# A change to a kernel

A Trainium2 kernel in raw Bass. Each change is traced through the code before it is run; then its result is given, and at the end why.

## The inputs

From the reference program:

~~~python
kernel_name = 'mk_rec_standalone_d1_rec_r8_3a41ec'
~~~

The reference program's inputs, by name, type and shape:

~~~text
r_x: float32 [512, 32, 128]
r_noise: float32 [512, 32, 8]
L0_rec_ln1_w: float32 [128]
L0_rec_ln1_b: float32 [128]
L0_rec_ln2_w: float32 [128]
L0_rec_ln2_b: float32 [128]
L0_rec_Wq: float32 [4, 128, 32]
L0_rec_Wk: float32 [4, 128, 32]
L0_rec_Wv: float32 [4, 128, 32]
L0_rec_Wo: float32 [128, 128]
L0_rec_bo: float32 [128]
L0_rec_Wr: float32 [128, 8]
L0_rec_br: float32 [8]
L0_rec_Wn: float32 [128, 8]
L0_rec_bn: float32 [8]
L0_rec_Wsk: float32 [128, 1]
L0_rec_bsk: float32 [1]
L0_rec_W1: float32 [8, 128, 512]
L0_rec_b1: float32 [8, 512]
L0_rec_W2: float32 [8, 512, 128]
L0_rec_b2: float32 [8, 128]
~~~

## The kernel

This version passes the check below. Parts that the changes do not touch are left out, as marked.

~~~python
from contextlib import ExitStack
import concourse.bass as bass
from concourse import mybir
ALU = mybir.AluOpType
ACT = mybir.ActivationFunctionType
AX = mybir.AxisListType
F32 = mybir.dt.float32
F32R = mybir.dt.float32r
BF16 = mybir.dt.bfloat16
U32 = mybir.dt.uint32
P = 128
EPS = 1e-5
NEG = -1e30
def wait(eng, sem, value):
    if not (isinstance(value, int) and value <= 0):
        eng.wait_ge(sem, value)
def build(nc, x, noise, ln1_w, ln1_b, ln2_w, ln2_b, Wq, Wk, Wv, Wo, bo, Wr, br, Wn, bn, Wsk, bsk,
          W1, b1, W2, b2, out):
    B, T, C = x.shape
    H, _, HS = Wq.shape
    E, _, HF = W1.shape
    K = 2
    N = B * T
    J = 4
    G = J * P
    NG = N // G
    NB = P // T
    CH = HF // P
    MG = K * N // G + E
    ER = N + G
    RW = 132
    LW = 96
    NL = 2 * E + 1
    FAR = 1 << 24
    SCALE = float(C) ** -0.5
# ... lines 36 to 45 left out
    with ctx:
        def sb(name, shape, dt=F32):
            return ctx.enter_context(nc.sbuf_tensor(name, shape, dt))
        def sem(name):
            return ctx.enter_context(nc.semaphore(name))
        ident = sb("ident", [P, P])
        before = sb("before", [P, P], BF16)
# ... lines 53 to 56 left out
        expert_no = sb("expert_no", [P, E])
        wq = sb("wq", [C, H, HS])
        wk = sb("wk", [C, H, HS])
        wv = sb("wv", [C, H, HS])
        wo = sb("wo", [C, C])
        wrouter = sb("wrouter", [C, LW])
        brouter = sb("brouter", [P, NL])
        bo_row = sb("bo_row", [P, C])
        norm1 = sb("norm1", [C, 2])
        norm2 = sb("norm2", [C, 2])
        one = sb("one", [P, 1])
# ... lines 68 to 73 stand in the diff
        var_eps = sb("var_eps", [P, 2, J])
        log_var = sb("log_var", [P, 2, J])
        rstd0 = sb("rstd0", [P, 2, J])
# ... lines 77 to 82 stand in the diff
        qT = sb("qT", [C, G])
        kT = sb("kT", [C, G])
        v_sb = sb("v_sb", [P, 2, J, C])
        sc = sb("sc", [P, H, J, T])
        sc_m = sb("sc_m", [P, H, J, T])
        smax = sb("smax", [P, H, J])
        probs = sb("probs", [P, H, J, T])
        psum_row = sb("psum_row", [P, H, J])
        prec = sb("prec", [P, H, J])
        pn = sb("pn", [P, H, J, T])
        pT = sb("pT", [P, 2, H, J, T])
        oT = sb("oT", [C, J, NB, T])
        nT = sb("nT", [C, G])
        logit = sb("logit", [P, J, NL])
        nabs = sb("nabs", [P, J, E])
        nexp = sb("nexp", [P, J, E])
        nlog = sb("nlog", [P, J, E])
        spl = sb("spl", [P, J, E])
        nsp = sb("nsp", [P, J, E])
        noisy = sb("noisy", [P, J, E])
        top = sb("top", [P, J, 8])
        top_i = sb("top_i", [P, J, 8], U32)
# ... lines 105 to 116 stand in the diff
        token = sb("token", [P, K, J])
        pay = sb("pay", [P, 2, K, J, RW])
        blocks_of = sb("blocks_of", [P, E])
        over = sb("over", [P, E, NG])
        steps512 = sb("steps512", [P, NG])
        below = sb("below", [P, E, E])
# ... lines 123 to 141 left out
        bexp = sb("bexp", [P, 2, CH + 1])
# ... lines 143 to 145 left out
        h32 = sb("h32", [P, 2, G])
        hhi = sb("hhi", [P, CH, G], F32R)
# ... lines 148 to 155 left out
        ps = ctx.enter_context(nc.psum_tensor("ps", [P, 8, 512], F32))
# ... lines 157 to 170 left out
        s_cut_out = sem("cut_out")
        s_bias_out = sem("bias_out")
        s_blank_set = sem("blank_set")
# ... lines 174 to 185 stand in the diff
        s_q_copied = sem("q_copied")
        s_k_made = sem("k_made")
        s_k_copied = sem("k_copied")
        s_v_made = sem("v_made")
        s_v_copied = sem("v_copied")
        s_s_made = sem("s_made")
        s_s_masked = sem("s_masked")
        s_s_max = sem("s_max")
        s_s_less = sem("s_less")
        s_exp_made = sem("exp_made")
        s_p_sum = sem("p_sum")
        s_p_inv = sem("p_inv")
        s_p_norm = sem("p_norm")
        s_pT_made = sem("pT_made")
        s_o_made = sem("o_made")
        s_oT_made = sem("oT_made")
        s_wo_made = sem("wo_made")
        s_x1_made = sem("x1_made")
        s_bo_added = sem("bo_added")
        s_z2T_made = sem("z2T_made")
        s_nT_made = sem("nT_made")
        s_logits_made = sem("logits_made")
# ... lines 208 to 214 stand in the diff
        s_pay_made = sem("pay_made")
        s_word_made = sem("word_made")
# ... lines 217 to 222 stand in the diff
        s_e_in2 = sem("e_in2")
        s_e_in3 = sem("e_in3")
        s_w_in0 = sem("w_in0")
# ... lines 226 to 231 left out
        s_h32_made = sem("h32_made")
        s_h_hi = sem("h_hi")
        s_h_lo = sem("h_lo")
        s_y_made = sem("y_made")
# ... lines 236 to 244 left out
        s_f_in2 = sem("f_in2")
        s_f_in3 = sem("f_in3")
        s_f_half = sem("f_half")
# ... lines 248 to 260 stand in the diff
        pay_u = pay[:].bitcast(U32)
        blank_u = blank[:].bitcast(U32)
        def pair(n, par, per):
            if isinstance(n, int):
                return (n // 2) * per
            return n * (per // 2) - par * (per // 2)
# ... lines 267 to 277 left out
        def tiles(a, n):
            return a[:, bass.ds(n * J, J), :]
        def tile(a, n, j):
            return a[:, bass.ds(n * J + j, 1), :]
# ... lines 282 to 289 left out
        def apart(eng, *waits):
            known = [(q, v if isinstance(v, int) else eng.to_reg(v)) for q, v in waits]
            if not all(isinstance(v, int) for _, v in known):
                eng.wait_ge(s_pool_consts, 1)
            for q, v in known:
                wait(eng, q, v)
        def live(n):
            return not isinstance(n, int) or 0 <= n < NG
        def inner(i, other):
            return not isinstance(i, int) or 0 <= other < MG
        def upto(n):
            return min(n, NG) if isinstance(n, int) else n
        block = ctx.enter_context(nc.Block())
# ... lines 303 to 309 stand in the diff
            sp.dma_start(norm1[:, 0:1], ln1_w.unsqueeze(1)).then_inc(s_consts_in, 16)
            sp.dma_start(norm1[:, 1:2], ln1_b.unsqueeze(1)).then_inc(s_consts_in, 16)
            sp.dma_start(norm2[:, 0:1], ln2_w.unsqueeze(1)).then_inc(s_consts_in, 16)
            sp.dma_start(norm2[:, 1:2], ln2_b.unsqueeze(1)).then_inc(s_consts_in, 16)
# ... lines 314 to 325 left out
            sp.dma_start(noise_sb[:], noise_t).then_inc(s_noise_in, 16)
# ... lines 327 to 329 left out
            with nc.allow_non_contiguous_dma(reason="a few KB of biases"):
                for e in range(E):
                    sp.dma_start(bias_t[:, e, 0:CH], b1[e].rearrange("(k p) -> p k", p=P)).then_inc(s_biases_in, 16)
                    sp.dma_start(bias_t[:, e, CH:CH + 1], b2[e].unsqueeze(1)).then_inc(s_biases_in, 16)
# ... lines 334 to 348 left out
            for q in sent:
                sp.wait_ge(q, SENT * NG // 2)
            def load_block(i, slot):
                row = sp.value_load(rows_at[0:1, bass.ds(i, 1)], min_val=0, max_val=E * ER + (E - 1) * G)
# ... lines 353 to 359 left out
                sp.dma_start(wexp[:, par].bitcast(F32), wsplit[bass.ds(at, P), :]).then_inc(w_in[par], 16)
                sp.dma_start(bexp[:, par], biases[bass.ds(at, P), :]).then_inc(w_in[par], 16)
# ... lines 362 to 364 left out
            def load_results(n, slot):
                apart(sp, (s_f_made, n - 3))
                for k in range(K):
                    sp.dma_start(yin[slot][:, k], results_t[:, k, bass.ds(n * J, J), :]).then_inc(f_in[slot], 16)
# ... lines 369 to 374 left out
        def _(pe):
            def transposes(to, of, ready):
                for j in range(J):
                    m = nc.tensor.transpose(to[:, j * P:(j + 1) * P], of[:, j], ident[:])
                m.then_inc(ready, 1)
            def step(t, par):
                odd = 1 - par
                n = t
                if live(n):
                    apart(pe, (s_k_copied, n + 1),
                              (s_oT_made, n - 1))
                    for j in range(J):
                        for b in range(NB):
                            for h in range(H):
                                at = slice(j * P + b * T, j * P + (b + 1) * T)
                                m = nc.tensor.matmul(ps[b * T:(b + 1) * T, h, j * T:(j + 1) * T],
                                                     qT[h * HS:(h + 1) * HS, at], kT[h * HS:(h + 1) * HS, at],
                                                     start=True, stop=True,
                                                     tile_position=(h * HS, b * T))
# ... lines 394 to 407 stand in the diff
                    nc.tensor.matmul(ps[:, 4, :], wq[:].rearrange("c h s -> c (h s)"), hT[:],
                                     start=True, stop=True).then_inc(s_q_made, 1)
# ... lines 410 to 418 stand in the diff
                        nc.tensor.matmul(rank, before[:], hot_any[:, j, :], start=True, stop=(j == 0))
                        for i in range(j):
                            nc.tensor.matmul(rank, ones[:], hot_any[:, i, :], start=False, stop=(i == j - 1))
                    for j in range(J):
# ... lines 423 to 440 stand in the diff
                    for j in range(J):
                        m = nc.tensor.matmul(ps[:, 5, j * P:(j + 1) * P], hT[:, j * P:(j + 1) * P],
                                             wv[:].rearrange("c h s -> c (h s)"), start=True, stop=True)
                    m.then_inc(s_v_made, 1)
                n = t - 1
                if live(n):
                    pe.wait_ge(s_oT_made, n + 1)
                    wait(pe, s_q_copied, upto(n + 3))
                    for j in range(J):
                        m = nc.tensor.matmul(ps[:, 4, j * P:(j + 1) * P], oT[:, j].rearrange("c b t -> c (b t)"),
                                             wo[:], start=True, stop=True)
                    m.then_inc(s_wo_made, 1)
                n = t - 2
                if live(n):
                    pe.wait_ge(s_nT_made, n + 1)
                    wait(pe, s_route, n * ROUTE)
# ... lines 457 to 459 left out
                    m.then_inc(s_logits_made, 1)
# ... lines 461 to 463 left out
            def rows_in(i, slot):
                pe.wait_ge(e_in[slot], quad(i, slot, 16) + 16)
                wait(pe, s_x32_made, i)
                transposes(ps[:, 5, :], xg[slot][:, :, 0:C], s_xgT_made)
            def rows_out(i):
                wait(pe, s_yT_made, i + 1)
                wait(pe, s_yrow_copied, i)
                transposes(ps[:, 6, :], yT[:].rearrange("c (j p) -> c j p", j=J), s_yrow_made)
            def experts(i, slot):
                par = slot % 2
                pe.wait_ge(s_x_lo, i + 1)
                pe.wait_ge(w_in[par], pair(i, par, 32) + 32)
# ... lines 476 to 482 stand in the diff
                if inner(i, i + 1):
                    rows_in(i + 1, (slot + 1) % 4)
                if inner(i, i - 1):
                    rows_out(i - 1)
                wait(pe, s_yT_made, i)
                for c in range(CH):
                    w_hi = wexp[:, par, HF + c * P:HF + (c + 1) * P]
                    w_lo = wexp[:, par, 3 * HF + c * P:3 * HF + (c + 1) * P]
                    pe.wait_ge(s_h_lo, i * CH + c + 1)
                    nc.tensor.matmul(ps[:, 4, :], w_hi, hhi[:, c], start=(c == 0), stop=False)
                    nc.tensor.matmul(ps[:, 4, :], w_lo, hhi[:, c], start=False, stop=False)
                    m = nc.tensor.matmul(ps[:, 4, :], w_hi, hlo[:, c], start=False, stop=(c == CH - 1))
                m.then_inc(s_y_made, 1)
            pe.wait_ge(s_route, NG * ROUTE)
            pe.wait_ge(s_x1_made, NG)
            pe.wait_ge(s_nT_made, NG)
            rows_in(0, 0)
            blocks(nc.tensor, experts)
# ... lines 501 to 516 stand in the diff
                    nc.scalar.activation(nexp[:], nabs[:], ACT.Exp, scale=-1.0).then_inc(s_noise_exp, 1)
                    act.wait_ge(s_noise_exp, n + 1)
                    nc.scalar.activation(nlog[:], nexp[:], ACT.Ln, bias=one[:]).then_inc(s_noise_log, 1)
                n = t + 1
                if live(n):
                    act.wait_ge(s_z1T_made, n + 1)
                    wait(act, s_v_made, n)
                    nc.scalar.activation(hT[:], ps[:, 4, :], ACT.Identity, bias=norm1[:, 1:2],
# ... lines 525 to 546 stand in the diff
                    wait(act, s_s_made, n)
# ... lines 548 to 572 stand in the diff
                nc.scalar.activation(x32[:], ps[:, 5, :], ACT.Identity, bias=norm2[:, 1:2],
                                     scale=norm2[:, 0:1]).then_inc(s_x32_made, 1)
            def experts(i, slot):
                par = slot % 2
                for c in range(CH):
                    act.wait_ge(s_h_made, i * CH + c + 1)
# ... lines 579 to 584 stand in the diff
                wait(act, s_yrow_made, i)
                nc.scalar.activation(yT[:], ps[:, 4, :], ACT.Identity,
                                     bias=bexp[:, par, CH:CH + 1]).then_inc(s_yT_made, 1)
            affine_rows(0)
            blocks(nc.scalar, experts)
            def store(n, par):
                act.wait_ge(s_f_made, n + 1)
                act.dma_start(out_t[:, bass.ds(n * J, J), :], fin[:, par]).then_inc(f_out[par], 16)
            with nc.scalar.Fori(0, NG - 1, 2) as n:
                store(n, 0)
                store(n + 1, 1)
            for q in f_out:
                act.wait_ge(q, 16 * NG // 2)
# ... lines 598 to 673 stand in the diff
                    ev.tensor_tensor(sc[:], ps[:, 0:H, 0:P].rearrange("p h (j u) -> p h j u", u=T),
                                     causal[:].unsqueeze(1).unsqueeze(1).to_broadcast([P, H, J, T]),
                                     ALU.add).then_inc(s_s_masked, 1)
                    dve.wait_ge(s_s_masked, n + 1)
                    ev.tensor_reduce(smax[:], sc[:], AX.X, ALU.max).then_inc(s_s_max, 1)
                    dve.wait_ge(s_s_max, n + 1)
                    wait(dve, s_exp_made, n)
                    ev.tensor_tensor(sc_m[:], sc[:], smax[:].unsqueeze(3).to_broadcast([P, H, J, T]),
# ... lines 682 to 737 stand in the diff
            dve.wait_ge(s_biases_in, 16 * 4)
            dve.wait_ge(s_noise_in, 16)
            pipeline(nc.vector, step)
            dve.wait_ge(s_route, NG * ROUTE)
            ev.tensor_tensor(count[:], fill[:], region_no[:], ALU.subtract).then_inc(s_table, 1)
            dve.wait_ge(s_table, 1)
            ev.tensor_tensor(over[:], count[:].unsqueeze(2).to_broadcast([P, E, NG]),
                             steps512[:].unsqueeze(1).to_broadcast([P, E, NG]), ALU.is_gt).then_inc(s_table, 1)
            dve.wait_ge(s_table, 2)
            ev.tensor_reduce(blocks_of[:], over[:], AX.X, ALU.add).then_inc(s_table, 1)
            dve.wait_ge(s_table, 3)
            ev.tensor_tensor(ends3[:], below[:], blocks_of[:].unsqueeze(1).to_broadcast([P, E, E]),
                             ALU.mult).then_inc(s_table, 1)
            dve.wait_ge(s_table, 4)
            ev.tensor_reduce(ends[:], ends3[:], AX.X, ALU.add).then_inc(s_table, 1)
            ev.tensor_scalar(jump[:], blocks_of[:], float(-G), float(ER), ALU.mult, ALU.add).then_inc(s_table, 1)
            dve.wait_ge(s_table, 6)
            ev.tensor_tensor(past[:], ends[:].unsqueeze(1).to_broadcast([P, MG, E]),
                             block_no[:].unsqueeze(2).to_broadcast([P, MG, E]), ALU.is_le).then_inc(s_table, 1)
            dve.wait_ge(s_table, 7)
            ev.tensor_tensor(past_jump[:], past[:], jump[:].unsqueeze(1).to_broadcast([P, MG, E]),
                             ALU.mult).then_inc(s_table, 1)
            ev.tensor_reduce(exp_f[:], past[:], AX.X, ALU.add).then_inc(s_table, 1)
            dve.wait_ge(s_table, 9)
            ev.tensor_reduce(row_part[:], past_jump[:], AX.X, ALU.add).then_inc(s_table, 1)
            ev.tensor_scalar(weights_at[:], exp_f[:], float(E - 1), float(P), ALU.min, ALU.mult).then_inc(s_table, 1)
            dve.wait_ge(s_table, 11)
# ... lines 765 to 770 stand in the diff
                ev.tensor_copy(xhi[:, par], x32[:]).then_inc(s_x_hi, 1)
                dve.wait_ge(s_x_hi, i + 1)
                ev.tensor_tensor(xlo[:, par], x32[:], xhi[:, par].bitcast(F32), ALU.subtract).then_inc(s_x_lo, 1)
            def copy_rows(i, slot):
                dve.wait_ge(s_yrow_made, i + 1)
                wait(dve, res_out[slot], quad(i, slot, 16 * J))
                ev.tensor_copy(yrow[slot].rearrange("p j c -> p (j c)"), ps[:, 6, :]).then_inc(s_yrow_copied, 1)
# ... lines 778 to 785 stand in the diff
                    split_rows(i + 1, (slot + 1) % 2)
                if inner(i, i - 1):
                    copy_rows(i - 1, (slot - 1) % 4)
# ... lines 789 to 791 left out
            def combine(n, slot):
                par = slot % 2
                dve.wait_ge(f_in[slot], quad(n, slot, 16 * K) + 16 * K)
# ... lines 795 to 799 left out
                wait(dve, f_out[par], pair(n, par, 16))
# ... lines 801 to 810 left out
        def _(pool):
# ... lines 812 to 828 left out
            g.affine_select(in_batch[:], in_batch[:], pattern=[[-T, NB], [-1, T]], compare_op=ALU.is_ge, fill=NEG,
                            base=0, channel_multiplier=1).then_inc(s_batch_mask, 1)
            pool.wait_ge(s_batch_mask, 1)
            g.affine_select(in_batch[:], in_batch[:], pattern=[[-T, NB], [0, T]], compare_op=ALU.is_ge, fill=0.0,
                            base=0, channel_multiplier=1)
# ... lines 834 to 839 left out
            g.memset(pay[:], 0.0).then_inc(s_pay_zeroed, 1)
            g.memset(blank[:], 0.0).then_inc(s_blank_set, 1)
            pool.wait_ge(s_blank_set, 1)
            g.iota(blank_u[:, :, C:C + 1], [[0, J]], base=FAR, channel_multiplier=0).then_inc(s_blank_word, 1)
# ... lines 844 to 847 left out
            def split_weights(e):
                pool.wait_ge(s_raw_in, 32 * (e + 1))
                wait(pool, s_cut_out, 16 * e)
                g.tensor_copy(wcut[:, 0:2 * HF], wraw[:]).then_inc(s_cut_high, 1)
                pool.wait_ge(s_cut_high, e + 1)
                g.tensor_tensor(wcut[:, 2 * HF:4 * HF], wraw[:], wcut[:, 0:2 * HF].bitcast(F32),
                                ALU.subtract).then_inc(s_cut_low, 1)
# ... lines 855 to 858 left out
            def step(t, par):
                odd = 1 - par
                n = t - 2
                if live(n):
                    apart(pool, (sent[par], pair(n, par, SENT)),
                                (s_token_next, n + 1))
                    g.tensor_copy(pay_u[:, par, :, :, C], token[:]).then_inc(s_word_made, 1)
                    apart(pool, (s_word_made, n + 1))
# ... lines 867 to 878 stand in the diff
                        for j in range(J):
                            g.indirect_dma_start(rows, bass.IndirectOffsetOnAxis(
                                ap=rows_of[:, odd, k * J + j:k * J + j + 1], axis=0),
                                pay[:, odd, k, j, :], None).then_inc(sent[odd], 16)
                if isinstance(t, int):
                    e = t + 2 if t < NG // 2 else t - (NG - 3) + 7
# ... lines 885 to 916 left out
~~~

## The check

Each version is built for the chip and then run in the instruction-level simulator with its race detector on. The run must end, and the outputs must be finite and agree with the reference within bounds. A version can fail by a data race, a semaphore race, a deadlock, NaN or inf, wrong values, a read of memory that it has not written, or a refusal by the build. The simulator fills memory that was never written with NaN and refuses most reads of bytes that still belong to an earlier tile.

## Change 1, to the kernel above

~~~diff
--- before.py
+++ after.py
@@ -68,6 +68,12 @@
         xres = sb("xres", [P, N // P, C])
         noise_sb = sb("noise_sb", [P, N // P, E])
         gates = sb("gates", [P, N // P, K])
+        keep = sb("keep", [P, N // P])
+        gdiff = sb("gdiff", [P, N // P])
+        gexp = sb("gexp", [P, N // P])
+        gden = sb("gden", [P, N // P])
+        gfirst = sb("gfirst", [P, N // P])
+        gsecond = sb("gsecond", [P, N // P])
         fill = sb("fill", [P, E])
         stats = sb("stats", [P, 2, J, 6])
         moments = sb("moments", [P, 2, J, 2])
@@ -77,6 +83,7 @@
         newt_a = sb("newt_a", [P, 2, J])
         newt_b = sb("newt_b", [P, 2, J])
         rstd = sb("rstd", [P, 2, J])
+        shift = sb("shift", [P, 2, J])
         z1 = sb("z1", [P, 2, J, C])
         z2 = sb("z2", [P, 2, J, C])
         hT = sb("hT", [C, G])
@@ -105,12 +112,6 @@
         top_f = sb("top_f", [P, K, J])
         hot = sb("hot", [P, K, J, E])
         hot_any = sb("hot_any", [P, J, E], BF16)
-        gdiff = sb("gdiff", [P, J])
-        gexp = sb("gexp", [P, J])
-        gden = sb("gden", [P, J])
-        gfirst = sb("gfirst", [P, J])
-        gsecond = sb("gsecond", [P, J])
-        keep = sb("keep", [P, J])
         rowno = sb("rowno", [P, J, E])
         rowhot = sb("rowhot", [P, K * J, E])
         rows_of = sb("rows_of", [P, 2, K * J], U32)
@@ -174,12 +175,11 @@
         s_blank_word = sem("blank_word")
         s_blank_out = sem("blank_out")
         s_pay_zeroed = sem("pay_zeroed")
-        s_norm1 = sem("norm1")
-        s_norm1_log = sem("norm1_log")
-        s_norm1_r0 = sem("norm1_r0")
-        s_norm2 = sem("norm2")
-        s_norm2_log = sem("norm2_log")
-        s_norm2_r0 = sem("norm2_r0")
+        s_norm = sem("norm")
+        s_norm_log = sem("norm_log")
+        s_norm_r0 = sem("norm_r0")
+        s_z1 = sem("z1_made")
+        s_z2 = sem("z2_made")
         s_z1T_made = sem("z1T_made")
         s_hT_made = sem("hT_made")
         s_q_made = sem("q_made")
@@ -208,7 +208,6 @@
         s_route = sem("route")
         s_noise_exp = sem("noise_exp")
         s_noise_log = sem("noise_log")
-        s_gate_exp = sem("gate_exp")
         s_rank_made = sem("rank_made")
         s_pay_word = sem("pay_word")
         s_token_next = sem("token_next")
@@ -217,6 +216,8 @@
         s_sent0 = sem("sent0")
         s_sent1 = sem("sent1")
         s_table = sem("table")
+        s_gate_exp = sem("gate_exp")
+        s_gate = sem("gate")
         s_pads_out = sem("pads_out")
         s_e_in0 = sem("e_in0")
         s_e_in1 = sem("e_in1")
@@ -248,13 +249,12 @@
         s_f_made = sem("f_made")
         s_f_out0 = sem("f_out0")
         s_f_out1 = sem("f_out1")
-        norm_step, norm_log, norm_r0 = [s_norm1, s_norm2], [s_norm1_log, s_norm2_log], [s_norm1_r0, s_norm2_r0]
         x_in, sent, w_in = [s_x_in0, s_x_in1], [s_sent0, s_sent1], [s_w_in0, s_w_in1]
         e_in = [s_e_in0, s_e_in1, s_e_in2, s_e_in3]
         res_out = [s_res_out0, s_res_out1, s_res_out2, s_res_out3]
         f_in, f_out = [s_f_in0, s_f_in1, s_f_in2, s_f_in3], [s_f_out0, s_f_out1]
         NORM = 7
-        ROUTE = 21
+        ROUTE = 16
         SENT = 16 * K * J
         CONSTS = 16 * 11
         TABLE = 13
@@ -303,7 +303,7 @@
         @block.sync
         def _(sp):
             def load_x(n, par):
-                apart(sp, (s_norm1, (n - 1) * NORM))
+                apart(sp, (s_z1, n - 1))
                 sp.dma_start(tiles(xres, n), xt[:, bass.ds(n * J, J), :]).then_inc(x_in[par], 16)
             load_x(0, 0)
             load_x(1, 1)
@@ -394,14 +394,9 @@
                     m.then_inc(s_s_made, 1)
                 n = t + 1
                 if live(n):
-                    pe.wait_ge(s_norm1, (n + 1) * NORM)
+                    pe.wait_ge(s_z1, n + 1)
                     wait(pe, s_x1_made, n - 2)
                     transposes(ps[:, 4, :], z1[:, odd], s_z1T_made)
-                n = t - 2
-                if live(n):
-                    pe.wait_ge(s_norm2, (n + 1) * NORM)
-                    wait(pe, s_k_copied, upto(n + 3))
-                    transposes(ps[:, 6, :], z2[:, par], s_z2T_made)
                 n = t + 1
                 if live(n):
                     pe.wait_ge(s_hT_made, n + 1)
@@ -410,9 +405,21 @@
                     wait(pe, s_nT_made, n - 2)
                     nc.tensor.matmul(ps[:, 6, :], wk[:].rearrange("c h s -> c (h s)"), hT[:],
                                      start=True, stop=True).then_inc(s_k_made, 1)
+                n = t - 1
+                if live(n):
+                    apart(pe, (s_pT_made, n + 1),
+                              (s_s_masked, upto(n + 2)))
+                    for j in range(J):
+                        for h in range(H):
+                            for b in range(NB):
+                                m = nc.tensor.matmul(ps[h * HS:(h + 1) * HS, b, P + j * T:P + (j + 1) * T],
+                                                     v_sb[b * T:(b + 1) * T, odd, j, h * HS:(h + 1) * HS],
+                                                     pT[b * T:(b + 1) * T, odd, h, j, :], start=True, stop=True,
+                                                     tile_position=(b * T, h * HS))
+                    m.then_inc(s_o_made, 1)
                 n = t - 3
                 if live(n):
-                    pe.wait_ge(s_route, n * ROUTE + 10)
+                    pe.wait_ge(s_route, n * ROUTE + 12)
                     wait(pe, s_route, n * ROUTE)
                     for j in range(J):
                         rank = ps[:, 7, 384 + j * E:384 + (j + 1) * E]
@@ -423,18 +430,11 @@
                         m = nc.tensor.matmul(ps[:, 7, 416:416 + E], ones[:], hot_any[:, j, :],
                                              start=(j == 0), stop=(j == J - 1))
                     m.then_inc(s_rank_made, 1)
-                n = t - 1
-                if live(n):
-                    apart(pe, (s_pT_made, n + 1),
-                              (s_s_masked, upto(n + 2)))
-                    for j in range(J):
-                        for h in range(H):
-                            for b in range(NB):
-                                m = nc.tensor.matmul(ps[h * HS:(h + 1) * HS, b, P + j * T:P + (j + 1) * T],
-                                                     v_sb[b * T:(b + 1) * T, odd, j, h * HS:(h + 1) * HS],
-                                                     pT[b * T:(b + 1) * T, odd, h, j, :], start=True, stop=True,
-                                                     tile_position=(b * T, h * HS))
-                    m.then_inc(s_o_made, 1)
+                n = t - 2
+                if live(n):
+                    pe.wait_ge(s_z2, n + 1)
+                    wait(pe, s_k_copied, upto(n + 3))
+                    transposes(ps[:, 6, :], z2[:, par], s_z2T_made)
                 n = t + 1
                 if live(n):
                     wait(pe, s_v_copied, n)
@@ -476,7 +476,7 @@
                 for c in range(CH):
                     w_hi = wexp[:, par, c * P:(c + 1) * P]
                     w_lo = wexp[:, par, 2 * HF + c * P:2 * HF + (c + 1) * P]
-                    wait(pe, s_h32_made, (i - 1) * CH + c + 1)
+                    wait(pe, s_h_hi, (i - 1) * CH + c + 1)
                     nc.tensor.matmul(ps[:, c, :], w_hi, xhi[:, par], start=True, stop=False)
                     nc.tensor.matmul(ps[:, c, :], w_hi, xlo[:, par], start=False, stop=False)
                     nc.tensor.matmul(ps[:, c, :], w_lo, xhi[:, par], start=False, stop=True).then_inc(s_h_made, 1)
@@ -501,16 +501,19 @@
             rows_out(MG - 1)
         @block.scalar
         def _(act):
-            def norm_power(w, n):
-                act.wait_ge(norm_step[w], n * NORM + 3)
-                nc.scalar.activation(log_var[:, w], var_eps[:, w], ACT.Ln).then_inc(norm_log[w], 1)
-                act.wait_ge(norm_log[w], n + 1)
-                nc.scalar.activation(rstd0[:, w], log_var[:, w], ACT.Exp, scale=-0.5).then_inc(norm_r0[w], 1)
+            def norm_rows(z, which, n):
+                for j in range(J):
+                    m = nc.scalar.activation(z[:, j:j + 1], tile(xres, n, j), ACT.Identity,
+                                             bias=shift[:, which, j:j + 1], scale=rstd[:, which, j:j + 1])
+                return m
             def step(t, par):
                 odd = 1 - par
-                n = t + 2
-                if live(n):
-                    norm_power(0, n)
+                which = slice(0 if live(t + 2) else 1, 2 if live(t - 2) else 1)
+                if live(t + 2) or live(t - 2):
+                    act.wait_ge(s_norm, (t + 2) * NORM + 3)
+                    nc.scalar.activation(log_var[:, which], var_eps[:, which], ACT.Ln).then_inc(s_norm_log, 1)
+                    act.wait_ge(s_norm_log, t + 3)
+                    nc.scalar.activation(rstd0[:, which], log_var[:, which], ACT.Exp, scale=-0.5).then_inc(s_norm_r0, 1)
                 n = t - 3
                 if live(n):
                     act.wait_ge(s_route, n * ROUTE + 2)
@@ -525,22 +528,14 @@
                                          scale=norm1[:, 0:1]).then_inc(s_hT_made, 1)
                 n = t - 2
                 if live(n):
-                    act.wait_ge(s_z2T_made, n + 1)
-                    wait(act, s_logits_made, n)
-                    nc.scalar.activation(nT[:], ps[:, 6, :], ACT.Identity, bias=norm2[:, 1:2],
-                                         scale=norm2[:, 0:1]).then_inc(s_nT_made, 1)
-                    wait(act, sent[par], pair(n, par, SENT))
-                    nc.scalar.activation(pay[:, par, :, :, 0:C], z2[:, par].unsqueeze(1).to_broadcast([P, K, J, C]),
-                                         ACT.Copy).then_inc(s_pay_made, 1)
-                n = t
-                if live(n):
-                    act.wait_ge(s_s_less, n + 1)
-                    wait(act, s_p_norm, n)
-                    nc.scalar.activation(probs[:], sc_m[:], ACT.Exp, scale=SCALE).then_inc(s_exp_made, 1)
-                n = t - 3
-                if live(n):
-                    act.wait_ge(s_route, n * ROUTE + 11)
-                    nc.scalar.activation(gexp[:], gdiff[:], ACT.Exp).then_inc(s_gate_exp, 1)
+                    act.wait_ge(s_norm, (t + 3) * NORM)
+                    wait(act, s_z2T_made, n - 1)
+                    norm_rows(z2[:, par], 1, n).then_inc(s_z2, 1)
+                n = t + 2
+                if live(n):
+                    act.wait_ge(s_norm, (t + 3) * NORM)
+                    wait(act, s_z1T_made, n - 1)
+                    norm_rows(z1[:, par], 0, n).then_inc(s_z1, 1)
                 n = t + 1
                 if live(n):
                     act.wait_ge(s_q_made, n + 1)
@@ -548,25 +543,40 @@
                     nc.scalar.activation(qT[:], ps[:, 4, :], ACT.Copy).then_inc(s_q_copied, 1)
                     act.wait_ge(s_k_made, n + 1)
                     nc.scalar.activation(kT[:], ps[:, 6, :], ACT.Copy).then_inc(s_k_copied, 1)
+                n = t
+                if live(n):
+                    act.wait_ge(s_s_less, n + 1)
+                    wait(act, s_p_norm, n)
+                    nc.scalar.activation(probs[:], sc_m[:], ACT.Exp, scale=SCALE).then_inc(s_exp_made, 1)
                 n = t - 1
                 if live(n):
                     act.wait_ge(s_o_made, n + 1)
                     wait(act, s_wo_made, n)
                     nc.scalar.activation(oT[:], ps[:, 0:NB, P:2 * P].rearrange("c b (j t) -> c j b t", t=T),
                                          ACT.Copy).then_inc(s_oT_made, 1)
+                n = t - 2
+                if live(n):
+                    act.wait_ge(s_z2T_made, n + 1)
+                    wait(act, s_logits_made, n)
+                    nc.scalar.activation(nT[:], ps[:, 6, :], ACT.Identity, bias=norm2[:, 1:2],
+                                         scale=norm2[:, 0:1]).then_inc(s_nT_made, 1)
                 n = t + 1
                 if live(n):
                     act.wait_ge(s_v_made, n + 1)
                     wait(act, s_o_made, n - 1)
                     nc.scalar.activation(v_sb[:, odd].rearrange("p j c -> p (j c)"), ps[:, 5, :],
                                          ACT.Copy).then_inc(s_v_copied, 1)
-                n = t - 1
-                if live(n):
-                    norm_power(1, n)
+                n = t - 2
+                if live(n):
+                    wait(act, sent[par], pair(n, par, SENT))
+                    nc.scalar.activation(pay[:, par, :, :, 0:C], z2[:, par].unsqueeze(1).to_broadcast([P, K, J, C]),
+                                         ACT.Copy).then_inc(s_pay_made, 1)
             nc.scalar.preload_act_table_set("natural_log_exp_and_others")
             act.wait_ge(s_consts_in, CONSTS)
             act.wait_ge(s_pool_consts, 1)
             pipeline(nc.scalar, step)
+            act.wait_ge(s_route, NG * ROUTE)
+            nc.scalar.activation(gexp[:], gdiff[:], ACT.Exp).then_inc(s_gate_exp, 1)
             def affine_rows(i):
                 act.wait_ge(s_xgT_made, i + 1)
                 wait(act, s_x_lo, i)
@@ -579,6 +589,10 @@
                     wait(act, s_h_lo, i * CH + c - 1)
                     nc.scalar.activation(h32[:, c % 2], ps[:, c, :], ACT.Relu,
                                          bias=bexp[:, par, c:c + 1]).then_inc(s_h32_made, 1)
+                    if c == 0:
+                        wait(act, s_y_made, i)
+                    nc.scalar.activation(hhi[:, c], ps[:, c, :], ACT.Relu,
+                                         bias=bexp[:, par, c:c + 1]).then_inc(s_h_hi, 1)
                 if inner(i, i + 1):
                     affine_rows(i + 1)
                 act.wait_ge(s_y_made, i + 1)
@@ -598,76 +612,60 @@
         @block.vector
         def _(dve):
             ev = nc.vector
-            def norm_stats(w, n):
-                for j in range(J):
-                    m = ev.bn_stats(stats[:, w, j:j + 1], tile(xres, n, j))
-                m.then_inc(norm_step[w], 1)
-                apart(dve, (norm_step[w], n * NORM + 1))
-                for j in range(J):
-                    m = ev.bn_aggr(moments[:, w, j], stats[:, w, j])
-                m.then_inc(norm_step[w], 1)
-                dve.wait_ge(norm_step[w], n * NORM + 2)
-                ev.tensor_scalar(var_eps[:, w], moments[:, w, :, 1], EPS, None, ALU.add).then_inc(norm_step[w], 1)
-            def norm_rows(w, n, z):
-                dve.wait_ge(norm_r0[w], n + 1)
-                ev.tensor_tensor(newt_a[:, w], rstd0[:, w], rstd0[:, w], ALU.mult).then_inc(norm_step[w], 1)
-                dve.wait_ge(norm_step[w], n * NORM + 4)
-                ev.scalar_tensor_tensor(newt_b[:, w], newt_a[:, w], -0.5, var_eps[:, w], ALU.mult,
-                                        ALU.mult).then_inc(norm_step[w], 1)
-                dve.wait_ge(norm_step[w], n * NORM + 5)
-                ev.scalar_tensor_tensor(rstd[:, w], newt_b[:, w], 1.5, rstd0[:, w], ALU.add,
-                                        ALU.mult).then_inc(norm_step[w], 1)
-                dve.wait_ge(norm_step[w], n * NORM + 6)
-                for j in range(J):
-                    m = ev.tensor_scalar(z[:, j:j + 1], tile(xres, n, j), moments[:, w, j, 0:1], rstd[:, w, j:j + 1],
-                                         ALU.subtract, ALU.mult)
-                m.then_inc(norm_step[w], 1)
             def step(t, par):
                 odd = 1 - par
-                n = t + 2
-                if live(n):
-                    apart(dve, (x_in[par], pair(n, par, 16) + 16))
-                    norm_stats(0, n)
+                norms = [(w, n) for w, n in ((1, t - 2), (0, t + 2)) if live(n)]
+                which = slice(0 if live(t + 2) else 1, 2 if live(t - 2) else 1)
+                base = (t + 2) * NORM
+                n = t - 2
+                if live(n):
+                    dve.wait_ge(s_wo_made, n + 1)
+                    dve.wait_ge(s_bo_added, n + 1)
+                    ev.tensor_tensor(tiles(xres, n), ps[:, 4, :].rearrange("p (j c) -> p j c", j=J), tiles(xres, n),
+                                     ALU.add).then_inc(s_x1_made, 1)
+                if norms:
+                    if live(t + 2):
+                        apart(dve, (x_in[par], pair(t + 2, par, 16) + 16))
+                        wait(dve, s_z1, t + 2)
+                    for w, n in norms[::-1]:
+                        if w == 1:
+                            apart(dve, (s_x1_made, n + 1))
+                            wait(dve, s_z2, n)
+                        for j in range(J):
+                            m = ev.bn_stats(stats[:, w, j:j + 1], tile(xres, n, j))
+                    m.then_inc(s_norm, 1)
+                    apart(dve, (s_norm, base + 1))
+                    for w, n in norms:
+                        for j in range(J):
+                            m = ev.bn_aggr(moments[:, w, j], stats[:, w, j])
+                    m.then_inc(s_norm, 1)
                 n = t - 3
                 if live(n):
                     dve.wait_ge(s_logits_made, n + 1)
                     ev.tensor_tensor(logit[:], ps[:, 7, 0:J * LW].rearrange("p (j l) -> p j l", j=J)[:, :, 0:NL],
                                      brouter[:].unsqueeze(1).to_broadcast([P, J, NL]), ALU.add).then_inc(s_route, 1)
+                if norms:
+                    dve.wait_ge(s_norm, base + 2)
+                    ev.tensor_scalar(var_eps[:, which], moments[:, which, :, 1], EPS, None, ALU.add).then_inc(s_norm, 1)
+                n = t - 3
+                if live(n):
                     dve.wait_ge(s_route, n * ROUTE + 1)
                     zn = logit[:, :, E:2 * E]
                     ev.scalar_tensor_tensor(nabs[:], zn, -1.0, zn, ALU.mult, ALU.max).then_inc(s_route, 1)
-                n = t + 2
-                if live(n):
-                    wait(dve, s_z1T_made, n - 1)
-                    norm_rows(0, n, z1[:, par])
-                n = t - 3
-                if live(n):
-                    zn = logit[:, :, E:2 * E]
-                    dve.wait_ge(s_noise_log, n + 1)
-                    ev.scalar_tensor_tensor(spl[:], zn, 0.0, nlog[:], ALU.max, ALU.add).then_inc(s_route, 1)
-                    dve.wait_ge(s_route, n * ROUTE + 3)
-                    ev.tensor_tensor(nsp[:], spl[:], tiles(noise_sb, n), ALU.mult).then_inc(s_route, 1)
-                    dve.wait_ge(s_route, n * ROUTE + 4)
-                    ev.tensor_tensor(noisy[:], nsp[:], logit[:, :, 0:E], ALU.add).then_inc(s_route, 1)
-                    apart(dve, (s_route, n * ROUTE + 5))
-                    for j in range(J):
-                        m = ev.max(top[:, j], noisy[:, j])
-                    m.then_inc(s_route, 1)
-                    apart(dve, (s_route, n * ROUTE + 6))
-                    for j in range(J):
-                        m = ev.max_index(top_i[:, j], top[:, j], noisy[:, j])
-                    m.then_inc(s_route, 1)
-                    dve.wait_ge(s_route, n * ROUTE + 7)
-                    ev.tensor_copy(top_f[:], top_i[:, :, 0:K].rearrange("p j k -> p k j")).then_inc(s_route, 1)
-                    dve.wait_ge(s_route, n * ROUTE + 8)
-                    ev.tensor_tensor(hot[:].rearrange("p k j e -> p (k j) e"),
-                                     top_f[:].rearrange("p k j -> p (k j)").unsqueeze(2).to_broadcast([P, K * J, E]),
-                                     expert_no[:].unsqueeze(1).to_broadcast([P, K * J, E]),
-                                     ALU.is_equal).then_inc(s_route, 1)
-                    dve.wait_ge(s_route, n * ROUTE + 9)
-                    wait(dve, s_rank_made, n)
-                    ev.tensor_tensor(hot_any[:], hot[:, 0], hot[:, 1], ALU.add).then_inc(s_route, 1)
-                    ev.tensor_tensor(gdiff[:], top[:, :, 1], top[:, :, 0], ALU.subtract).then_inc(s_route, 1)
+                    ev.tensor_scalar(keep[:, bass.ds(n * J, J)], logit[:, :, 2 * E], 0.0, None,
+                                     ALU.is_le).then_inc(s_route, 1)
+                if norms:
+                    dve.wait_ge(s_norm_r0, t + 3)
+                    ev.tensor_tensor(newt_a[:, which], rstd0[:, which], rstd0[:, which], ALU.mult).then_inc(s_norm, 1)
+                    dve.wait_ge(s_norm, base + 4)
+                    ev.scalar_tensor_tensor(newt_b[:, which], newt_a[:, which], -0.5, var_eps[:, which], ALU.mult,
+                                            ALU.mult).then_inc(s_norm, 1)
+                    dve.wait_ge(s_norm, base + 5)
+                    ev.scalar_tensor_tensor(rstd[:, which], newt_b[:, which], 1.5, rstd0[:, which], ALU.add,
+                                            ALU.mult).then_inc(s_norm, 1)
+                    dve.wait_ge(s_norm, base + 6)
+                    ev.scalar_tensor_tensor(shift[:, which], moments[:, which, :, 0], -1.0, rstd[:, which], ALU.mult,
+                                            ALU.mult).then_inc(s_norm, 1)
                 n = t
                 if live(n):
                     dve.wait_ge(s_s_made, n + 1)
@@ -682,56 +680,60 @@
                                      ALU.subtract).then_inc(s_s_less, 1)
                 n = t - 3
                 if live(n):
-                    ev.tensor_scalar(keep[:], logit[:, :, 2 * E], 0.0, None, ALU.is_le).then_inc(s_route, 1)
-                    dve.wait_ge(s_gate_exp, n + 1)
-                    ev.tensor_scalar(gden[:], gexp[:], 1.0, None, ALU.add).then_inc(s_route, 1)
-                    dve.wait_ge(s_route, n * ROUTE + 13)
-                    ev.reciprocal(gfirst[:], gden[:]).then_inc(s_route, 1)
-                    dve.wait_ge(s_route, n * ROUTE + 14)
-                    ev.tensor_tensor(tiles(gates, n)[:, :, 0:1], gfirst[:].unsqueeze(2), keep[:].unsqueeze(2),
-                                     ALU.mult).then_inc(s_route, 1)
-                    ev.tensor_tensor(gsecond[:], gexp[:], gfirst[:], ALU.mult).then_inc(s_route, 1)
-                    dve.wait_ge(s_route, n * ROUTE + 16)
-                    ev.tensor_tensor(tiles(gates, n)[:, :, 1:2], gsecond[:].unsqueeze(2), keep[:].unsqueeze(2),
-                                     ALU.mult).then_inc(s_route, 1)
+                    zn = logit[:, :, E:2 * E]
+                    dve.wait_ge(s_noise_log, n + 1)
+                    ev.scalar_tensor_tensor(spl[:], zn, 0.0, nlog[:], ALU.max, ALU.add).then_inc(s_route, 1)
+                    dve.wait_ge(s_route, n * ROUTE + 4)
+                    ev.tensor_tensor(nsp[:], spl[:], tiles(noise_sb, n), ALU.mult).then_inc(s_route, 1)
+                    dve.wait_ge(s_route, n * ROUTE + 5)
+                    ev.tensor_tensor(noisy[:], nsp[:], logit[:, :, 0:E], ALU.add).then_inc(s_route, 1)
+                    apart(dve, (s_route, n * ROUTE + 6))
+                    for j in range(J):
+                        m = ev.max(top[:, j], noisy[:, j])
+                    m.then_inc(s_route, 1)
+                    apart(dve, (s_route, n * ROUTE + 7))
+                    for j in range(J):
+                        m = ev.max_index(top_i[:, j], top[:, j], noisy[:, j])
+                    m.then_inc(s_route, 1)
+                    ev.tensor_tensor(gdiff[:, bass.ds(n * J, J)], top[:, :, 1], top[:, :, 0],
+                                     ALU.subtract).then_inc(s_route, 1)
+                    dve.wait_ge(s_route, n * ROUTE + 8)
+                    ev.tensor_copy(top_f[:], top_i[:, :, 0:K].rearrange("p j k -> p k j")).then_inc(s_route, 1)
+                    dve.wait_ge(s_route, n * ROUTE + 10)
+                    ev.tensor_tensor(hot[:].rearrange("p k j e -> p (k j) e"),
+                                     top_f[:].rearrange("p k j -> p (k j)").unsqueeze(2).to_broadcast([P, K * J, E]),
+                                     expert_no[:].unsqueeze(1).to_broadcast([P, K * J, E]),
+                                     ALU.is_equal).then_inc(s_route, 1)
+                    dve.wait_ge(s_route, n * ROUTE + 11)
+                    wait(dve, s_rank_made, n)
+                    ev.tensor_tensor(hot_any[:], hot[:, 0], hot[:, 1], ALU.add).then_inc(s_route, 1)
                 n = t
                 if live(n):
                     dve.wait_ge(s_exp_made, n + 1)
                     ev.tensor_reduce(psum_row[:], probs[:], AX.X, ALU.add).then_inc(s_p_sum, 1)
                     dve.wait_ge(s_p_sum, n + 1)
+                    wait(dve, s_p_norm, n)
                     ev.reciprocal(prec[:], psum_row[:]).then_inc(s_p_inv, 1)
-                    dve.wait_ge(s_p_inv, n + 1)
-                    ev.tensor_tensor(pn[:], probs[:], prec[:].unsqueeze(3).to_broadcast([P, H, J, T]),
-                                     ALU.mult).then_inc(s_p_norm, 1)
+                n = t - 3
+                if live(n):
+                    dve.wait_ge(s_rank_made, n + 1)
+                    ev.tensor_tensor(rowno[:], ps[:, 7, 384:384 + J * E].rearrange("p (j e) -> p j e", e=E),
+                                     fill[:].unsqueeze(1).to_broadcast([P, J, E]), ALU.add).then_inc(s_route, 1)
+                    dve.wait_ge(s_route, n * ROUTE + 13)
+                    for k in range(K):
+                        m = ev.tensor_tensor(rowhot[:, k * J:(k + 1) * J], hot[:, k], rowno[:], ALU.mult)
+                    m.then_inc(s_route, 1)
+                    ev.tensor_tensor(fill[:], fill[:], ps[:, 7, 416:416 + E], ALU.add).then_inc(s_route, 1)
+                    dve.wait_ge(s_route, n * ROUTE + 14)
+                    wait(dve, sent[odd], pair(n, odd, SENT))
+                    with nc.allow_low_precision(reason="a sum of row numbers below 2 ** 24"):
+                        ev.tensor_reduce(rows_of[:, odd], rowhot[:], AX.X, ALU.add).then_inc(s_route, 1)
+                n = t
+                if live(n):
                     dve.wait_ge(s_p_norm, n + 1)
                     wait(dve, s_o_made, n - 1)
                     ev.transpose(pT[:, par].rearrange("p h j t -> p (h j t)"),
                                  pn[:].rearrange("p h j t -> p (h j t)")).then_inc(s_pT_made, 1)
-                n = t - 3
-                if live(n):
-                    dve.wait_ge(s_rank_made, n + 1)
-                    ev.tensor_tensor(rowno[:], ps[:, 7, 384:384 + J * E].rearrange("p (j e) -> p j e", e=E),
-                                     fill[:].unsqueeze(1).to_broadcast([P, J, E]), ALU.add).then_inc(s_route, 1)
-                    dve.wait_ge(s_route, n * ROUTE + 18)
-                    for k in range(K):
-                        m = ev.tensor_tensor(rowhot[:, k * J:(k + 1) * J], hot[:, k], rowno[:], ALU.mult)
-                    m.then_inc(s_route, 1)
-                    dve.wait_ge(s_route, n * ROUTE + 19)
-                    wait(dve, sent[odd], pair(n, odd, SENT))
-                    with nc.allow_low_precision(reason="a sum of row numbers below 2 ** 24"):
-                        ev.tensor_reduce(rows_of[:, odd], rowhot[:], AX.X, ALU.add).then_inc(s_route, 1)
-                    ev.tensor_tensor(fill[:], fill[:], ps[:, 7, 416:416 + E], ALU.add).then_inc(s_route, 1)
-                n = t - 1
-                if live(n):
-                    dve.wait_ge(s_wo_made, n + 1)
-                    dve.wait_ge(s_bo_added, n + 1)
-                    ev.tensor_tensor(tiles(xres, n), ps[:, 4, :].rearrange("p (j c) -> p j c", j=J), tiles(xres, n),
-                                     ALU.add).then_inc(s_x1_made, 1)
-                    apart(dve, (s_x1_made, n + 1))
-                    norm_stats(1, n)
-                    wait(dve, s_z2T_made, n - 1)
-                    wait(dve, s_pay_made, n - 1)
-                    norm_rows(1, n, z2[:, odd])
             dve.wait_ge(s_pool_consts, 1)
             ev.tensor_reduce(causal[:], in_batch[:].rearrange("p b u -> p u b"), AX.X, ALU.add).then_inc(s_causal_made, 1)
             dve.wait_ge(s_causal_made, 1)
@@ -765,6 +767,16 @@
             ev.scalar_tensor_tensor(rows_at[:], block_no[:], float(G), row_part[:], ALU.mult,
                                     ALU.add).then_inc(s_table, 1)
             ev.tensor_copy(fill_u[:], fill[:]).then_inc(s_table, 1)
+            dve.wait_ge(s_gate_exp, 1)
+            ev.tensor_scalar(gden[:], gexp[:], 1.0, None, ALU.add).then_inc(s_gate, 1)
+            dve.wait_ge(s_gate, 1)
+            ev.reciprocal(gfirst[:], gden[:]).then_inc(s_gate, 1)
+            dve.wait_ge(s_gate, 2)
+            ev.tensor_tensor(gates[:, :, 0], gfirst[:], keep[:], ALU.mult).then_inc(s_gate, 1)
+            ev.tensor_tensor(gsecond[:], gexp[:], gfirst[:], ALU.mult).then_inc(s_gate, 1)
+            dve.wait_ge(s_gate, 4)
+            ev.tensor_tensor(gates[:, :, 1], gsecond[:], keep[:], ALU.mult).then_inc(s_gate, 1)
+            dve.wait_ge(s_gate, 5)
             def split_rows(i, par):
                 dve.wait_ge(s_x32_made, i + 1)
                 wait(dve, s_h_made, (i - 1) * CH)
@@ -778,8 +790,6 @@
             def experts(i, slot):
                 wait(dve, s_y_made, i)
                 for c in range(CH):
-                    dve.wait_ge(s_h32_made, i * CH + c + 1)
-                    ev.tensor_copy(hhi[:, c], h32[:, c % 2]).then_inc(s_h_hi, 1)
                     dve.wait_ge(s_h_hi, i * CH + c + 1)
                     ev.tensor_tensor(hlo[:, c], h32[:, c % 2], hhi[:, c].bitcast(F32), ALU.subtract).then_inc(s_h_lo, 1)
                 if inner(i, i + 1):
@@ -867,12 +877,18 @@
                     g.tensor_scalar(token[:], token[:], float(G), None, ALU.add).then_inc(s_token_next, 1)
                 n = t + 2
                 if live(n):
-                    apart(pool, (s_norm1, (n + 1) * NORM))
+                    apart(pool, (s_z1, n + 1))
                     g.tensor_tensor(tiles(xres, n), tiles(xres, n), bo_row[:].unsqueeze(1).to_broadcast([P, J, C]),
                                     ALU.add).then_inc(s_bo_added, 1)
+                n = t
+                if live(n):
+                    apart(pool, (s_p_inv, n + 1),
+                                (s_pT_made, n))
+                    g.tensor_tensor(pn[:], probs[:], prec[:].unsqueeze(3).to_broadcast([P, H, J, T]),
+                                    ALU.mult).then_inc(s_p_norm, 1)
                 n = t - 3
                 if live(n):
-                    apart(pool, (s_route, n * ROUTE + 20),
+                    apart(pool, (s_route, n * ROUTE + 16),
                                 (s_pay_made, n + 1),
                                 (s_word_made, n + 1))
                     for k in range(K):
~~~

### Trace

1. Hunks in order.
- Buffers: `keep`, `gdiff`, `gexp`, `gden`, `gfirst`, `gsecond` become [P, N // P]; `shift` [P, 2, J] is new; the [P, J] forms go.
- Semaphores: six norm semaphores become `s_norm`, `s_norm_log`, `s_norm_r0`, plus `s_z1`, `s_z2`; `s_gate` is new and `s_gate_exp` is redeclared later.
- Constants: `ROUTE` 21 to 16; `NORM` stays 7.
- SP: `load_x` waits on `s_z1`.
- PE: z1T waits on `s_z1`. z2T (bank 6) moves from before the q/k matmuls to after the rank matmuls. The attention output (banks 0 to NB-1) moves before rank. The rank threshold becomes +12. The expert matmuls wait on `s_h_hi`.
- ACT: joint Ln/Exp for both norms; z1 and z2 are made here; blocks are reordered; one final `gexp`; `hhi` is written here.
- DVE: joint norms, x1 for n = t-2, routing reordered, gates after the tables.
- Pool: bo add waits on `s_z1`; `pn` is made here.

2. Route count. DVE increments: logit 1, nabs 2, keep 3, spl 4, nsp 5, noisy 6, max 7, max_index 8, gdiff 9, top_f 10, hot 11, hot_any 12, rowno 13, rowhot 14, fill 15, rows_of 16. This equals `ROUTE = 16`. PE's +12 meets `hot_any`, ACT's +2 meets `nabs`, Pool's +16 meets `rows_of`. The `fill` update comes after the wait for 13, so `rowno` has finished reading the old `fill`.

3. Norm count. Increments per step: stats 1, aggr 2, var_eps 3, newt_a 4, newt_b 5, rstd 6, shift 7. At t=-2, base=0: ACT waits for 3, makes `s_norm_log` 1 and `s_norm_r0` 1; DVE waits `t + 3` = 1. At t=2, base=28, `which` = 0:2 on both engines; ACT waits for 31, then for 35 before the rows. With NG of at least 4 the steps -2 to NG+1 all count, so nothing is skipped.

4. Can DVE overwrite `rstd` or `shift` while ACT reads them? For w=0 `wait(dve, s_z1, t + 2)` requires z1 of t+1. For w=1 `wait(dve, s_z2, n)` requires z2 of n-1. Both precede the new writes. `rstd0` is rewritten by ACT only after `s_norm` reaches base+3, beyond the previous step's 7. The [P, 1] pointer scale and bias are legal ScalarE operands.

5. xres chain for tile n: DMA, DVE stats, ACT z1, Pool bo add behind `(s_z1, n + 1)`, DVE x1 behind `s_bo_added`, stats, then ACT z2 after `s_norm` 7. Each link has a wait. x1 of t-2 at the head of DVE step t needs wo of t-2, which PE issues in step t-1. PE's `wait(pe, s_x1_made, n - 2)` with n=t+1 wants x1 of t-2, now produced in the same step t at its start, before anything PE has yet to issue. This closes.

6. `pn` on Pool: `(s_p_inv, n + 1)` orders `prec` and `probs`; `(s_pT_made, n)` orders reuse of `pn`; ACT rewrites `probs` behind `s_p_norm`, and the new `wait(dve, s_p_norm, n)` protects `prec`. DVE transposes after `s_p_norm` n+1.

7. PE step order after the change: scores(t), z1T(t+1), q(t+1), k(t+1), output(t-1), rank(t-3), z2T(t-2), v(t+1), wo(t-1), logits(t-2). The k block keeps its context lines, with n = t+1:
`wait(pe, s_nT_made, n - 2)`
before the matmul into `ps[:, 6, :]`. So k(t+1) needs `s_nT_made` at t-1, meaning nT of block t-2. Who produces it, and from what?

8. ACT makes nT(n), n=t-2, after `act.wait_ge(s_z2T_made, n + 1)`. `s_z2T_made` is raised only by `transposes(ps[:, 6, :], z2[:, par], s_z2T_made)` on PE, for n=t-2, now after k in the same step. Before the change that transpose stood before k, so the threshold could be met.
- t=-1: n=0, value -2, skipped by `wait`.
- t=0: n=1, value -1, skipped.
- t=1: n=2, value 0, skipped.
- t=2: n=3, value 1, a real wait. PE's first z2T is z2T(0), issued only when `live(t - 2)` at t=2, after this k matmul. `s_z2T_made` is 0, so ACT cannot make nT(0), so `s_nT_made` is 0.

PE stands at k(3) waiting for nT(0); nT(0) waits for z2T(0), which sits behind k(3) in PE's own stream.

9. Could another line lift it? `s_nT_made` has one incrementer, the nT activation. PE matmuls and waits follow program order; the Trainium skill allows only LDWEIGHTS to be pulled ahead, never a matmul past a blocked wait. `live(3)` holds when NG is at least 4, which the static and looped pipeline (`t - (NG - 3) + 7`) suggests. The driver `pipeline` is left out, but every engine's block order inside `step` is printed. The cycle therefore holds on every schedule.

10. A second fault in the same move: z2T(t-2) waits `s_k_copied` only to `upto(n + 3)` = t+1, the copy of k(t), though bank 6 now holds k(t+1), whose copy is number t+2. The wait `s_z2` n+1 is met before ACT reaches `kT`, and the pT, `s_s_masked` and route +12 waits do not require that copy. This would be a bank 6 race, but at t=2 PE does not get past k(3), and at t<2 z2T is not live.

11. Remaining places, briefly. Expert phase: `hhi` is written by ACT after `h32` in order; PE's reuse of bank c waits on `s_h_hi`, later than both reads; `h32` reuse waits on `s_h_lo`; `hhi` reuse waits on `s_y_made`. Gate tail: counts 1, 2, 4, 5 fit, and `gexp` waits `NG * ROUTE`. SBUF growth is a few small rows; the total cannot be formed.

12. Weighing. The circular wait PE k(3), nT(0), z2T(0) is certain and met at t=2. The bank 6 race lies behind it and is never reached. No earlier race was found in steps -2 to 1. The forecast is a deadlock.

Verdict before the run: it deadlocks (chance of passing: 3 in 100).

### Result

The version failed with a data race.

~~~text
PsumBankConflict: PSUM bank conflict (core 0): PE WRITE(ps) and the earlier DVE READ(ps) both use PSUM bank 0, partitions 0-31, and nothing orders them: the earlier instruction is DVE instruction #41 and engine PE is only synchronized with DVE instructions through #40.
Prior Instruction I-4359 : DVE TensorTensor wait:S[s_made]>=1 out=[dt.float32@sc_set:[[512, 128], [1, 512]]] in=[dt.float32@ps_set:[[4096, 128], [512, 4], [1, 128]], dt.float32@causal_set:[[32, 128], [0, 4], [0, 4], [1, 32]]] op=AluOpType.add  update:S[s_masked]++1
Current Instruction I-927 :  PE Matmult wait:S[k_copied]>=2 out=[dt.float32@ps_set:[[4096, 32], [1, 32]]] in=[dt.float32@kT_set:[[512, 32], [1, 32]], dt.float32@qT_set:[[512, 32], [1, 32]]] start_tensor_calc=True stop_tensor_calc=True tile_size=(32, 32) tile_position=(0, 0) 
~~~

## Trying a fix

PE's scores write to bank 0 behind `k_copied>=2` (so n = 1) meets DVE #41, the `s_masked` add reading block 0's scores; PE knows DVE only through #40. ACT's exp(t), behind `s_s_less`, used to precede the kT copy of t+1, so `s_k_copied` implied that add was over. The change moves the `ACT.Exp` block below the copy. From t = 1 the attention output's `s_s_masked` wait orders the next scores; at t = 0 it is not live. Scores must wait for masked(n-1) themselves; this keeps ACT's new order. The moved z2T has two more slips, named in steps 8 and 10: k(t+1) waits for nT(t-2), still behind it, and z2T counts only k(t)'s copy. The thresholds become `n - 3` and `upto(n + 4)`.

~~~diff
--- before.py
+++ after.py
@@ -384,4 +384,5 @@
                     apart(pe, (s_k_copied, n + 1),
                               (s_oT_made, n - 1))
+                    wait(pe, s_s_masked, n)
                     for j in range(J):
                         for b in range(NB):
@@ -403,5 +404,5 @@
                     nc.tensor.matmul(ps[:, 4, :], wq[:].rearrange("c h s -> c (h s)"), hT[:],
                                      start=True, stop=True).then_inc(s_q_made, 1)
-                    wait(pe, s_nT_made, n - 2)
+                    wait(pe, s_nT_made, n - 3)
                     nc.tensor.matmul(ps[:, 6, :], wk[:].rearrange("c h s -> c (h s)"), hT[:],
                                      start=True, stop=True).then_inc(s_k_made, 1)
@@ -434,5 +435,5 @@
                 if live(n):
                     pe.wait_ge(s_z2, n + 1)
-                    wait(pe, s_k_copied, upto(n + 3))
+                    wait(pe, s_k_copied, upto(n + 4))
                     transposes(ps[:, 6, :], z2[:, par], s_z2T_made)
                 n = t + 1
~~~

Scores(n) now follow masked(n-1), which needs scores(n-1) and other earlier work, none of it behind scores(n), so no cycle arises. k(t+1) waits for nT(t-3), from the previous step; z2T(t-2) waits for the copy of k(t+1), which ACT makes before nT, and `upto` caps it at NG. Banks 4, 5 and 7 stay ordered on recount, in the tail too. What remains is left-out code, ACT's rounding into `hhi`, or a further hidden fault; a pass is likely. Chance of passing: 85 in 100.

The patched version passed the check.

The run confirms that the three edited waits together pass; none was tested alone, and the patched version was not run on a chip. The patch cures the fault: PE now waits for the masking read itself. From step 2 on the new wait repeats what the output block's `s_s_masked` wait already gave one step earlier, so it adds order only before scores(1), and the change's block order stays. The same wait could stand as a third pair in `apart`.

## Why change 1 failed

The deciding rule is in the message and in the Trainium skill's page "PSUM — Partial Sum Buffer": a TensorE write and a VectorE read on one bank and quadrant must be ordered. Before the change that order was carried only by ACT's program order. A chip is exposed too. An overlap raises `PSUM_COLLISION` with wrong data, and an early write would replace scores not yet read.

The trace in hindsight. Step 12's "No earlier race was found in steps -2 to 1" is false. Step 1 noted only that ACT's "blocks are reordered", and step 7 listed "scores(t)" without testing its waits. No step asked what `s_k_copied` had implied through ACT's program order. Running scores(1) by hand gives thresholds 2 and 0, and the diff shows the `kT` copy now ahead of `act.wait_ge(s_s_less, n + 1)`.

The cycle of steps 7 to 9 follows from the printed waits for NG of at least 4, which step 9 infers, but it lies at t=2, whereas the reported pair is met at t=1, so no run showed it. The patched version lacks it: `n - 3` makes the threshold 0 at k(3). Step 10's bank 6 race, which no run showed either, is absent too: `upto(n + 4)` is t+2, the copy of k(t+1). The fault was ranked wrongly because an earlier one was missed.

To carry over. When a block is moved within one engine's stream, list which waits its semaphore and those of the blocks it moves past used to carry by program order, and recheck every consumer of those semaphores, especially in the first trips where other guards have a threshold of zero or are not live.
